# A change to a kernel

A Trainium2 kernel in Tile for eight cores. Each change is traced through the code before it is run; then its result is given, and at the end why.

## The inputs

From the reference program:

~~~python
kernel_name = 'mk_cond_resid_d1_seqx_r2_324d77'
_drawn_inputs = setup_float32
def setup_float32(seed: int=0):
    np.random.seed(seed)
    _w = jnp.asarray
    def _rec_inputs():
        import jax
        import jax.numpy as jnp
        _rk = jax.random.key(0)
        x = 7.22e-05 + 1 * jax.random.normal(jax.random.fold_in(_rk, 1), (16, 512, 1024), jnp.float32)
        _lenS = 512 - jax.random.randint(jax.random.fold_in(_rk, 7), (16,), 0, max(1, 512 // 4) + 1, jnp.int32)
        _lenS2 = 512 - jax.random.randint(jax.random.fold_in(_rk, 8), (16,), 0, max(1, 512 // 4) + 1, jnp.int32)
        cond_2048 = jax.random.bernoulli(jax.random.fold_in(_rk, 11), 0.5063, (16, 1024)).astype(jnp.float32)
        return (x, cond_2048)
    x, cond_2048 = _rec_inputs()
    def _L0_cond_setup():
        import jax, jax.numpy as jnp
        import numpy as np
        NH = 8
        NEG = -1e+30
        key = jax.random.key(0)
        k1, k2, k3, k4 = jax.random.split(key, 4)
        B, D, T = (4, 512, 1024)
        x = jax.random.normal(k1, (B, D, T), dtype=jnp.float32)
        mask = jax.random.randint(k2, (B, T), 0, 2).astype(jnp.float32)
        lim = float(np.sqrt(6.0 / (D + D)))
        Wq = jax.random.uniform(k3, (D, D), dtype=jnp.float32, minval=-lim, maxval=lim)
        Wo = jax.random.uniform(k4, (D, D), dtype=jnp.float32, minval=-lim, maxval=lim)
        return {'x': x, 'mask': mask, 'Wq': Wq, 'Wo': Wo}
    _L0_cond_all = _L0_cond_setup()
    _L0_cond_in = {k: v for k, v in _L0_cond_all.items() if k in ('Wq', 'Wo')}
    del _L0_cond_all
    return {'x': x, 'cond_2048': cond_2048, 'L0_cond_Wq': _L0_cond_in['Wq'], 'L0_cond_Wo': _L0_cond_in['Wo']}
def setup_float32(seed=0):
    import zlib
    import numpy as np
    out = dict(_drawn_inputs(seed))
    spreads = {}
    factors = {}
    for name, (base, spread) in spreads.items():
        noise = np.random.default_rng([zlib.crc32(name.encode()), seed]).standard_normal(out[name].shape)
        drawn = base * np.exp(spread * noise) if base else spread * noise
        out[name] = jnp.asarray(drawn.astype(out[name].dtype))
    for name, factor in factors.items():
        out[name] = (out[name] * factor).astype(out[name].dtype)
    return out
def setup_inputs():
    return {k: jnp.asarray(v).astype(jnp.bfloat16) for k, v in setup_float32(0).items()}
~~~

## The kernel

This version passes the check below.

~~~python
import numpy as np
from concourse import mybir
from concourse.libnrt import get_dma_mask_from_physical, logical_to_physical_core_id
BF = mybir.dt.bfloat16
F16 = mybir.dt.float16
F32 = mybir.dt.float32
I32 = mybir.dt.int32
U16 = mybir.dt.uint16
U32 = mybir.dt.uint32
AF = mybir.ActivationFunctionType
ALU = mybir.AluOpType
AX = mybir.AxisListType
ET = mybir.EngineType
NB = 2
H = 8
DK = 64
D = 512
T = 1024
NS = 576
NSG = 641
MCOL = NSG
UCOL = 0
SCALE = 0.125
QC = [[(0, 192), (192, 256), (448, 128)], [(0, 192), (192, 192), (384, 192)]]
TC = [[(0, 304), (304, 464), (768, 256)], [(0, 304), (304, 352), (656, 368)]]
TG = [[306, 468, 258], [306, 354, 372]]
NSW = 128
def input_shard_spec():
    return {
        "x": (("core_a", "core_b", "hbm"), None, None),
        "cond_2048": (("core_a", "core_b", "hbm"), None),
    }
def _consts():
    p = np.arange(128)
    cols = {}
    parts = []
    at = 0
    def put(name, a):
        nonlocal at
        a = np.asarray(a, dtype=np.float32)
        cols[name] = (at, at + a.shape[1])
        parts.append(a)
        at += a.shape[1]
    put("ident", np.eye(128))
    put("upper", (p[:, None] < p[None, :]))
    put("half", np.stack([np.broadcast_to(((p % 16) // 8 == h)[None, :], (128, 128)) for h in range(2)], 1).reshape(128, 256))
    put("sel", np.stack([(p[:, None] == 2 * np.arange(64)[None, :] + h) for h in range(2)], 1).reshape(128, 128))
    put("iota16", np.broadcast_to(np.arange(16)[None], (128, 16)))
    ic = np.concatenate([np.arange(36), np.arange(32, 36), [0]])
    put("iotac", np.broadcast_to(ic[None], (128, 41)))
    put("tval", p[:, None] * 8 + np.arange(8)[None])
    put("slot", np.stack([p, 128 + p, 256 + p, 384 + p, 512 + p % 64], 1))
    return np.concatenate(parts, 1).astype(np.float16), cols
def kernel(tc, ins, outs):
    nc = tc.nc
    out = outs[0]
    x_in, m_in, wq_in, wo_in = ins["x"], ins["cond_2048"], ins["L0_cond_Wq"], ins["L0_cond_Wo"]
    carr, cc_cols = _consts()
    ctab = nc.inline_tensor(carr)
    from contextlib import ExitStack
    es = ExitStack()
    with es:
        recvp = es.enter_context(tc.sbuf_pool(name="recv", bufs=1))
        cp = es.enter_context(tc.sbuf_pool(name="const", bufs=1))
        wp = es.enter_context(tc.sbuf_pool(name="work", bufs=1))
        xp = es.enter_context(tc.sbuf_pool(name="xi", bufs=5))
        bp = es.enter_context(tc.sbuf_pool(name="batch", bufs=2))
        pp = es.enter_context(tc.sbuf_pool(name="probs", bufs=4))
        ps_s = es.enter_context(tc.psum_pool(name="ps_s", bufs=2))
        ps_v = es.enter_context(tc.psum_pool(name="ps_v", bufs=2))
        ps_m = es.enter_context(tc.psum_pool(name="ps_m", bufs=2))
        NCH = NB * 6
        w0, w1, w2 = (2 * t for _, t in TC[0])
        early = [recvp.tile([128, 7 * (w0 + w1)], BF, name=f"early{pr}") for pr in range(2)]
        late = [recvp.tile([128, 7 * w2], BF, name=f"late{pr}") for pr in range(2)]
        next0 = [recvp.tile([128, 7 * 2 * TC[1][0][1]], BF, name=f"next{pr}") for pr in range(2)]
        def slots(tile, at, w):
            return tile[:, 7 * at:7 * (at + w)].rearrange("p (r w) -> p r w", r=7)
        recv = [slots(early[pr], 0, w0) for pr in range(2)] + [slots(early[pr], w0, w1) for pr in range(2)] + [slots(late[pr], 0, w2) for pr in range(2)]
        recv += [slots(next0[pr], 0, 2 * TC[1][0][1]) for pr in range(2)]
        n1, n2 = (2 * TC[1][c][1] for c in (1, 2))
        recv += [slots(early[pr], 0, n1) for pr in range(2)] + [slots(early[pr], n1, n2) for pr in range(2)]
        mk = cp.tile([128, NB, 8], BF, name="mk")
        ct = cp.tile([128, carr.shape[1]], F16, name="ct")
        xs = [wp.tile([128, 4, T], BF, name=f"x{b}") for b in range(NB)]
        wq = xp.tile([128, 4, D], BF, name="wq", tag="xi")
        wo = xp.tile([128, 4, D], BF, name="wo", tag="xi")
        with tc.manual_schedule(engines={ET.SP}):
            nc.sync.dma_start(out=mk[:], in_=m_in.rearrange("b (p j) -> p b j", j=8))
            nc.sync.dma_start(out=ct[:], in_=ctab[:, :])
            for pr in range(2):
                nc.sync.dma_start(out=xs[0][:, 2 * pr:2 * pr + 2], in_=x_in[0, 256 * pr:256 * (pr + 1), :].rearrange("(a p) t -> p a t", p=128))
                nc.sync.dma_start(out=wq[:, :, 256 * pr:256 * pr + 256], in_=wq_in.rearrange("(a p) i -> p a i", p=128)[:, :, 256 * pr:256 * pr + 256])
            for pr in range(2):
                nc.sync.dma_start(out=xs[1][:, 2 * pr:2 * pr + 2], in_=x_in[1, 256 * pr:256 * (pr + 1), :].rearrange("(a p) t -> p a t", p=128))
            nc.sync.dma_start(out=wo[:], in_=wo_in.rearrange("(a p) i -> p a i", p=128))
        def cst(name, lo=0, hi=None):
            a, b = cc_cols[name]
            return ct[:, a + lo:(b if hi is None else a + hi)]
        junk = cp.tile([128, 128], BF, name="junk")
        nc.vector.memset(junk[:].bitcast(U32), 0)
        one8 = cp.tile([128, 8], F32, name="one8")
        nc.vector.memset(one8[:], 1.0)
        onem = cp.tile([128, 128], F16, name="onem")
        nc.vector.memset(onem[:], 1.0)
        ident = cp.tile([128, 128], BF, name="ident")
        wqT = cp.tile([128, 4, D], BF, name="wqT")
        woT = cp.tile([128, 4, D], BF, name="woT")
        V = [wp.tile([128, 5, 4, 130], BF, name=f"V{b}") for b in range(NB)]
        qT = [wp.tile([128, 4, NS], BF, name=f"qT{b}") for b in range(NB)]
        oc = [wp.tile([128, 2, NS + 1, 2], BF, name=f"oc{b}") for b in range(NB)]
        def clear_pads(b):
            nc.gpsimd.memset(V[b][:, 4].rearrange("p a b -> p (a b)").bitcast(U32), 0)
        def warm(n):
            for _ in range(n):
                wt = ps_v.tile([128, 512], F32, name="wt", tag="pv")
                nc.tensor.matmul(wt[:], lhsT=junk[:, 0:128], rhs=junk[:].unsqueeze(1).to_broadcast([128, 4, 128]), start=True, stop=True)
        cs = cp.tile([128, NB, 8], F16, name="cs")
        rowtot = cp.tile([128, NB], F16, name="rowtot")
        offs = cp.tile([128, 2, NB], F32, name="offs")
        vi = cp.tile([128, NB, 8], I32, name="vi")
        ab = cp.tile([128, 2, NB, 8], I32, name="ab")
        abf = cp.tile([128, 2, NB, 8], F16, name="abf")
        tm = cp.tile([128, NB, 8], F16, name="tm")
        gidx = [cp.tile([128, 41], U16, name=f"gidx{b}") for b in range(NB)]
        uidx = [[cp.tile([128, -(-TG[b][c] // 16)], U16, name=f"uidx{b}_{c}") for c in range(3)] for b in range(NB)]
        valid = cp.tile([128, NB, 5], F32, name="valid")
        vm = cp.tile([128, NB, 8], F16, name="vm")
        def number_slots():
            for b in range(NB):
                nc.vector.tensor_tensor_scan(out=cs[:, b], data0=one8[:], data1=mk[:, b], initial=0.0, op0=ALU.mult, op1=ALU.add)
            nc.vector.tensor_copy(out=rowtot[:], in_=cs[:, :, 7])
            off = ps_m.tile([128, 2, NB], F32, name="off", tag="m")
            nc.tensor.matmul(off[:, 0], lhsT=cst("upper"), rhs=rowtot[:], start=True, stop=True)
            nc.tensor.matmul(off[:, 1], lhsT=onem[:], rhs=rowtot[:], start=True, stop=True)
            nc.vector.tensor_tensor(out=tm[:], in0=mk[:], in1=cst("tval").unsqueeze(1).to_broadcast([128, NB, 8]), op=ALU.mult)
            nc.vector.tensor_copy(out=ident[:], in_=cst("ident"))
            nc.vector.tensor_copy(out=offs[:], in_=off[:])
            nc.vector.scalar_tensor_tensor(out=vi[:], in0=cs[:], scalar=-1.0, in1=offs[:, 0].unsqueeze(2).to_broadcast([128, NB, 8]), op0=ALU.add, op1=ALU.add)
            nc.vector.tensor_scalar(out=ab[:, 0], in0=vi[:], scalar1=4, scalar2=None, op0=ALU.arith_shift_right)
            nc.vector.tensor_scalar(out=ab[:, 1], in0=vi[:], scalar1=15, scalar2=None, op0=ALU.bitwise_and)
            nc.vector.tensor_copy(out=abf[:], in_=ab[:])
        bmr = [cp.tile([128, 8, 8, 16], F16, name=f"bmr{b}") for b in range(NB)]
        am = [cp.tile([128, 8, 41], F16, name=f"am{b}") for b in range(NB)]
        um = [cp.tile([128, 2, 128], F16, name=f"um{b}") for b in range(NB)]
        def gather_digits(b):
            bm = cp.tile([128, 8, 16], F16, name=f"bm{b}")
            nc.vector.tensor_tensor(out=bm[:], in0=cst("iota16").unsqueeze(1).to_broadcast([128, 8, 16]), in1=abf[:, 1, b].unsqueeze(2).to_broadcast([128, 8, 16]), op=ALU.is_equal)
            nc.vector.tensor_tensor(out=am[b][:], in0=cst("iotac").unsqueeze(1).to_broadcast([128, 8, 41]), in1=abf[:, 0, b].unsqueeze(2).to_broadcast([128, 8, 41]), op=ALU.is_equal)
            nc.vector.tensor_tensor(out=bm[:], in0=bm[:], in1=tm[:, b].unsqueeze(2).to_broadcast([128, 8, 16]), op=ALU.mult)
            nc.vector.tensor_copy(out=bmr[b][:], in_=bm[:].unsqueeze(2).to_broadcast([128, 8, 8, 16]))
        def gather_index_sum(b, gp):
            for j in range(8):
                nc.tensor.matmul(gp, lhsT=bmr[b][:, j].rearrange("p a c -> p (a c)"), rhs=am[b][:, j], start=j == 0, stop=j == 7)
        def output_digits(b):
            nc.vector.scalar_tensor_tensor(out=vm[:, b], in0=vi[:, b], scalar=1.0, in1=mk[:, b], op0=ALU.add, op1=ALU.mult)
            for h in range(2):
                nc.vector.tensor_tensor(out=um[b][:, h].rearrange("p (a j) -> p a j", j=8), in0=vm[:, b].unsqueeze(1).to_broadcast([128, 16, 8]), in1=cst("half", 128 * h, 128 * h + 128).rearrange("p (a j) -> p a j", j=8), op=ALU.mult)
        def gather_index_store(b, gp):
            nc.vector.tensor_copy(out=gidx[b][:], in_=gp)
        def output_index_sum(b, up):
            for h in range(2):
                nc.tensor.matmul(up, lhsT=um[b][:, h], rhs=cst("sel", 64 * h, 64 * h + 64), start=h == 0, stop=h == 1)
        def output_index_store(b, up):
            for c in range(3):
                w = uidx[b][c].shape[1]
                lo = TC[b][c][0] // 16
                top = float(QC[b][c][0] + QC[b][c][1])
                m = min(w, 64 - lo)
                if m < w:
                    nc.vector.memset(uidx[b][c][:], 0)
                nc.vector.tensor_scalar_min(out=uidx[b][c][:, 0:m], in0=up[:, lo:lo + m], scalar1=top)
        def transpose_weight(src, dst, its, acts):
            for it in its:
                tp = ps_m.tile([128, D], BF, name="tp", tag="m")
                for ot in range(4):
                    nc.tensor.transpose(tp[:, 128 * ot:128 * (ot + 1)], src[:, ot, 128 * it:128 * (it + 1)], ident[:])
                if it in acts:
                    nc.scalar.copy(out=dst[:, it], in_=tp[:])
                else:
                    nc.vector.tensor_copy(out=dst[:, it], in_=tp[:])
        xc = [None] * NB
        xsum = [cp.tile([128, 4], F32, name=f"xsum{b}") for b in range(NB)]
        xi = {}
        def interleave(b, dt, act):
            pr, e = dt // 2, dt % 2
            if e == 0:
                xi[b, pr] = xp.tile([128, T, 2], BF, name="xi", tag="xi")
            if act:
                nc.scalar.activation(out=xi[b, pr][:, :, e], in_=xs[b][:, dt], func=AF.Copy, accum_out=xsum[b][:, dt:dt + 1])
            else:
                nc.vector.tensor_scalar(out=xi[b, pr][:, :, e], in0=xs[b][:, dt], scalar1=1.0, scalar2=None, op0=ALU.mult, op1=ALU.add, accum_out=xsum[b][:, dt:dt + 1])
        def gather_x_slot(b):
            xc[b] = bp.tile([128, 2, NSG + 1, 2], BF, name="xc")
        def gather_x(b, pr):
            nc.gpsimd.indirect_copy(
                out=xc[b][:, pr, 0:NSG, :].bitcast(U32).rearrange("p a b -> p (a b)"),
                data=xi[b, pr][:].bitcast(U32).rearrange("p a b -> p (a b)"),
                idxs=gidx[b][:, 0:41], i_know_this_is_slow=True)
        def mark_valid(b):
            nc.vector.tensor_scalar(out=valid[:, b], in0=cst("slot"), scalar1=offs[:, 1, b:b + 1], scalar2=None, op0=ALU.is_lt)
        def valid_columns(b):
            nc.gpsimd.tensor_copy(out=V[b][:, 0:4, :, 0:130:129], in_=valid[:, b, 0:4].unsqueeze(2).unsqueeze(3).to_broadcast([128, 4, 4, 2]))
            for e in range(2):
                r = slice(64 * e, 64 * e + 64)
                nc.gpsimd.tensor_copy(out=V[b][r, 4, :, 129 * e:129 * e + 1], in_=valid[r, b, 4:5].unsqueeze(1).to_broadcast([64, 4, 1]))
        def vproj(b, vp, st, dts):
            for dt in dts:
                nc.tensor.matmul(vp, lhsT=xc[b][:, dt // 2, 128 * st:128 * (st + 1), dt % 2], rhs=wqT[:, dt], start=dt == 0, stop=dt == 3)
        def vstore(b, vp, st, act):
            v3 = vp.rearrange("p (h d) -> p h d", h=4)
            vld = valid[:, b, st:st + 1]
            if st < 4:
                if act:
                    nc.scalar.activation(out=V[b][:, st, :, 1:129], in_=v3, func=AF.Copy, scale=vld)
                else:
                    nc.vector.tensor_scalar(out=V[b][:, st, :, 1:129], in0=v3, scalar1=vld, scalar2=None, op0=ALU.mult)
            else:
                for e in range(2):
                    r = slice(64 * e, 64 * e + 64)
                    nc.vector.tensor_scalar(out=V[b][r, st, :, 1 + 64 * e:65 + 64 * e], in0=v3[r, :, 64 * e:64 * e + 64], scalar1=vld[r], scalar2=None, op0=ALU.mult)
        def transpose_q(b, hp, act):
            tp = ps_m.tile([128, 640], BF, name="tq", tag="m")
            for st in range(5):
                nc.tensor.transpose(tp[:, 128 * st:128 * (st + 1)], V[b][:, st, hp, 1:129], ident[:])
            if act and hp % 2 == 0:
                nc.scalar.copy(out=qT[b][:, hp, 0:512], in_=tp[:, 0:512])
            else:
                nc.vector.tensor_copy(out=qT[b][:, hp, 0:512], in_=tp[:, 0:512])
            nc.vector.tensor_copy(out=qT[b][0:64, hp, 512:576], in_=tp[0:64, 512:576])
            nc.vector.tensor_copy(out=qT[b][64:128, hp, 512:576], in_=tp[64:128, 576:640])
        def mean_column(b):
            for pr in range(2):
                nc.vector.tensor_scalar_mul(out=xc[b][:, pr, MCOL, :], in0=xsum[b][:, 2 * pr:2 * pr + 2], scalar1=1.0 / T)
        def uniform_sum(b, qm):
            for mt in range(4):
                for dt in range(4):
                    nc.tensor.matmul(qm[:, mt:mt + 1], lhsT=wqT[:, dt, 128 * mt:128 * (mt + 1)], rhs=xc[b][:, dt // 2, MCOL, dt % 2:dt % 2 + 1], start=dt == 0, stop=dt == 3)
        def uniform_rows(s, qm):
            s.ctxT = bp.tile([128, 4, s.qn + 1], BF, name="ctxTu", tag="ctxT")
            nc.vector.tensor_copy(out=s.ctxT[:, :, UCOL], in_=qm)
        class Chunk:
            def __init__(s, b, c):
                s.b, s.c = b, c
                s.q0, s.qn = QC[b][c]
                s.nt = -(-s.qn // 128)
                s.at = [ti * (s.qn - 128) for ti in range(s.nt)]
                s.kpt = min(4, 512 // s.qn)
                s.u = 1 if c == 0 else 0
                s.P = {}
                s.g = {}
                s.y = {}
                s.ctxT = None
            def units(s):
                u = [(s, hp, k0) for hp in range(4) for k0 in range(0, 4, s.kpt)]
                u.insert(2 if s.c == 0 else 0, (s, -1, 0))
                return u
        def fill(u):
            s, hp, k0 = u
            b, q0, qn = s.b, s.q0, s.qn
            sp = ps_s.tile([128, 2, 512], F32, name="s", tag="s")
            if hp < 0:
                for h, e in ((0, 0), (2, 1), (1, 0), (3, 1), (2, 0), (0, 1), (3, 0), (1, 1)):
                    r = slice(64 * e, 64 * e + 64)
                    nc.tensor.matmul(sp[r, h // 2, (h % 2) * qn:(h % 2 + 1) * qn], lhsT=qT[b][r, h, 512:576], rhs=qT[b][r, h, q0:q0 + qn], start=True, stop=True)
                P = pp.tile([128, 4, qn], BF, name="P4", bufs=2)
                nc.scalar.activation(out=P[:].rearrange("p (a b) q -> p a (b q)", a=2), in_=sp[:, :, 0:2 * qn], func=AF.Exp, scale=SCALE)
                s.P4 = P
            else:
                for kt in range(s.kpt):
                    for e in range(2):
                        r = slice(64 * e, 64 * e + 64)
                        nc.tensor.matmul(sp[:, e, kt * qn:(kt + 1) * qn], lhsT=qT[b][r, hp, 128 * (k0 + kt):128 * (k0 + kt + 1)], rhs=qT[b][r, hp, q0:q0 + qn], start=True, stop=True)
                P = pp.tile([128, 2, s.kpt, qn], BF, name="P", tag="P")
                nc.scalar.activation(out=P[:].rearrange("p e k q -> p e (k q)"), in_=sp[:, :, 0:s.kpt * qn], func=AF.Exp, scale=SCALE)
                s.P[hp, k0] = P
        def pv(s, hp):
            b = s.b
            o2 = ps_v.tile([128, 2, 130], F32, name="pv", tag="pv")
            s.cn = getattr(s, "cn", {})
            cn = s.cn[hp] = bp.tile([128, 2, 2, DK], BF, name="cn")
            rc = bp.tile([128, 2, 2], F32, name="rc")
            nt, w = s.nt, 128
            for ti in range(nt):
                o = s.at[ti]
                for e in range(2):
                    for kt in range(5):
                        src = s.P[hp, kt // s.kpt * s.kpt][:, e, kt % s.kpt, o:o + w] if kt < 4 else s.P4[:, hp, o:o + w]
                        nc.tensor.matmul(o2[0:w, ti, 65 * e:65 * e + 65], lhsT=src, rhs=V[b][:, kt, hp, 65 * e:65 * e + 65], start=kt == 0, stop=kt == 4)
            nc.vector.reciprocal(rc[0:w, 0:nt], o2[0:w, 0:nt, 0:130:129])
            nc.vector.tensor_tensor(out=cn[0:w, 0:nt], in0=o2[0:w, 0:nt, 1:129].rearrange("p t (e d) -> p t e d", e=2), in1=rc[0:w, 0:nt].unsqueeze(3).to_broadcast([w, nt, 2, DK]), op=ALU.mult)
        def tail(s, hp):
            if s.ctxT is None:
                s.ctxT = bp.tile([128, 4, s.qn], BF, name="ctxT", tag=f"ctxT")
            tp = ps_m.tile([128, s.qn], BF, name="tc", tag="m")
            for ti in range(s.nt):
                nc.tensor.transpose(tp[:, s.at[ti]:s.at[ti] + 128], s.cn[hp][:, ti].rearrange("p e d -> p (e d)"), ident[:])
            nc.vector.tensor_copy(out=s.ctxT[:, hp, s.u:], in_=tp[:])
        def wo_proj(s, pr):
            b, c, q0, qn = s.b, s.c, s.q0, s.qn
            t0, tw = TC[b][c]
            op = ps_m.tile([128, 2, qn + s.u], F32, name="op", tag="m")
            for e in range(2):
                for hp in range(4):
                    nc.tensor.matmul(op[:, e], lhsT=woT[:, hp, 256 * pr + 128 * e:256 * pr + 128 * e + 128], rhs=s.ctxT[:, hp], start=hp == 0, stop=hp == 3)
            nc.vector.tensor_copy(out=oc[b][:, pr, 1 + q0 - s.u:1 + q0 + qn, :].rearrange("p q e -> p e q"), in_=op[:])
            g = bp.tile([128, TG[b][c], 2], BF, name=f"g{b}{c}", tag="g", bufs=2)
            nc.gpsimd.indirect_copy(
                out=g[:].bitcast(U32).rearrange("p a b -> p (a b)"),
                data=oc[b][:, pr, 0:1 + q0 + qn].bitcast(U32).rearrange("p a b -> p (a b)"),
                idxs=uidx[b][c][:], i_know_this_is_slow=True)
            s.g[pr] = g
        def finish(s, pr, parts):
            b, c = s.b, s.c
            t0, tw = TC[b][c]
            y = s.y.get(pr)
            if y is None:
                y = s.y[pr] = bp.tile([128, 2, tw], BF, name=f"y{b}{c}", tag="y", bufs=3)
            for a in parts:
                eng = nc.vector if pr == 0 else nc.gpsimd
                eng.tensor_tensor(out=y[:, a], in0=xs[b][:, 2 * pr + a, t0:t0 + tw], in1=s.g[pr][:, 0:tw, a], op=ALU.add)
            if parts[-1] == 1:
                ship((s.b * 3 + s.c) * 2 + pr, s.b, s.c, pr, y)
        def out_view(core, b, c, pr):
            t0, tw = TC[b][c]
            return out[core * NB + b].rearrange("(a p) t -> p a t", p=128)[:, 2 * pr:2 * pr + 2, t0:t0 + tw]
        link = [None, None]
        links = es.enter_context(ExitStack())
        def open_link(n, ks):
            links.close()
            link[0] = links.enter_context(tc.collective(replica_groups=[list(range(8))], shared_outs=[recv[k] for k in ks], sems=7 * len(ks), stream=f"s{n}"))
            link[1] = ks[0]
        def ship(k, b, c, pr, y):
            yf = y[:].rearrange("p a t -> p (a t)")
            cc, sems = link[0], link[0].sems[7 * (k - link[1]):7 * (k - link[1]) + 7]
            for arm in tc.SwitchCoreId([ET.Pool, ET.SP], n=NSW):
                me = arm.logical % 8
                root = logical_to_physical_core_id(arm.logical - me, arm.node_id_4)
                if me == 0:
                    cc.wait_entry_barrier(synchronizes=[])
                    nc.sync.dma_start(out=out_view(0, b, c, pr), in_=y[:])
                    for r in range(1, 8):
                        ph = logical_to_physical_core_id(arm.logical + r, arm.node_id_4)
                        cc.wait_inc(sems[r - 1], bin(get_dma_mask_from_physical(ph, root)).count("1"), acquire=[recv[k][:, r - 1]])
                        nc.sync.dma_start(out=out_view(r, b, c, pr), in_=recv[k][:, r - 1].rearrange("p (a t) -> p a t", a=2))
                else:
                    mask = get_dma_mask_from_physical(int(arm) % 128, root)
                    cc.remote_dma(recv[k][:, me - 1], yf, remote_sem=sems[me - 1], pid=root % 8, routing_id=arm.pa.rid, dma_engine_mask=mask)
        with tc.manual_schedule(engines={ET.PE, ET.DVE, ET.Activation, ET.Pool}):
            clear_pads(0)
            open_link(0, range(8))
            warm(6)
            number_slots()
            warm(8)
            gather_digits(0)
            gp = ps_m.tile([128, 41], F32, name="gp", tag="m")
            gather_index_sum(0, gp[:])
            gather_index_store(0, gp[:])
            interleave(0, 0, True)
            interleave(0, 1, True)
            gather_x_slot(0)
            gather_x(0, 0)
            transpose_weight(wq, wqT, (0, 1), (1,))
            interleave(0, 2, True)
            interleave(0, 3, False)
            gather_x(0, 1)
            for b in range(NB):
                mark_valid(b)
                if b == 1:
                    clear_pads(1)
                valid_columns(b)
            warm(5)
            chunks = [Chunk(b, c) for b in range(NB) for c in range(3)]
            units = [u for s in chunks for u in s.units()]
            va = [ps_s.tile([128, 2, 512], F32, name="s", tag="s") for _ in range(2)]
            vps = [va[st // 2][:, st % 2] for st in range(4)]
            gather_digits(1)
            for b in range(NB):
                output_digits(b)
            vproj(0, vps[0], 0, (0, 1))
            transpose_weight(wq, wqT, (2,), (2,))
            vproj(0, vps[1], 1, (0, 1))
            transpose_weight(wq, wqT, (3,), ())
            v4 = ps_m.tile([128, D], F32, name="vp", tag="m")
            vps.append(v4[:])
            for st in range(2, 5):
                vproj(0, vps[st], st, (0, 1))
            misc = ps_v.tile([128, 256], F32, name="misc", tag="pv")
            gp, ups, qmp = misc[:, 0:41], [misc[:, 64 + 64 * b:128 + 64 * b] for b in range(NB)], misc[:, 192:196]
            gather_index_sum(1, gp)
            interleave(1, 0, True)
            interleave(1, 1, False)
            gather_index_store(1, gp)
            mean_column(0)
            gather_x_slot(1)
            gather_x(1, 0)
            interleave(1, 2, True)
            interleave(1, 3, False)
            gather_x(1, 1)
            for st in range(5):
                vproj(0, vps[st], st, (2, 3))
            for b in range(NB):
                output_index_sum(b, ups[b])
            uniform_sum(0, qmp)
            for st in range(5):
                vstore(0, vps[st], st, st in (0, 2, 3))
            vq = ps_v.tile([128, 512], F32, name="vq", tag="pv")
            vproj(1, vq[:], 0, (0, 1))
            extra = {}
            def place(i, f):
                extra.setdefault(i, []).append(f)
            for hp in range(4):
                transpose_q(0, hp, True)
            uniform_rows(chunks[0], qmp)
            for b in range(NB):
                output_index_store(b, ups[b])
            fill(units[0])
            vproj(1, vq[:], 0, (2, 3))
            vstore(1, vq[:], 0, False)
            def vpiece(st):
                vp = ps_m.tile([128, D], F32, name="vp", tag="m")
                vproj(1, vp[:], st, range(4))
                vstore(1, vp[:], st, False)
            def uniform1():
                qp = ps_m.tile([128, 8], F32, name="qp", tag="m")
                uniform_sum(1, qp[:, 0:4])
                uniform_rows(chunks[3], qp[:, 0:4])
            place(1, lambda: transpose_weight(wo, woT, (0, 1), ()))
            place(3, lambda: transpose_weight(wo, woT, (2, 3), ()))
            for st in range(1, 5):
                place(5 + 2 * st, lambda st=st: vpiece(st))
            place(5, lambda: mean_column(1))
            for hp, at in enumerate((20, 22, 22, 23)):
                place(at, lambda hp=hp: transpose_q(1, hp, False))
            place(25, uniform1)
            later, after = {}, {}
            done = set()
            for i, (s, hp, k0) in enumerate(units):
                if 0 < i + 1 < len(units):
                    fill(units[i + 1])
                for f in extra.pop(i, []):
                    f()
                for f in after.pop(i, []):
                    f()
                for f in later.pop(i, []):
                    f()
                if hp >= 0 and k0 + s.kpt >= 4:
                    ok = max(i, units.index((s, -1, 0)))
                    after.setdefault(ok + 1, []).append(lambda s=s, h=hp: pv(s, h))
                    later.setdefault(ok + 3, []).append(lambda s=s, h=hp: tail(s, h))
                    if hp == 3:
                        later.setdefault(ok + 4, []).append(lambda s=s: wo_proj(s, 0))
                        later.setdefault(ok + 4, []).append(lambda s=s: wo_proj(s, 1))
                        later.setdefault(ok + 5, []).append(lambda s=s: finish(s, 0, (0,)))
                        later.setdefault(ok + 6, []).append(lambda s=s: finish(s, 0, (1,)))
                        later.setdefault(ok + 6, []).append(lambda s=s: finish(s, 1, (0, 1)))
                        if s.b == 1 and s.c < 2:
                            later.setdefault(ok + 7, []).append(lambda k=8 + 2 * s.c: open_link(k, (k, k + 1)))
            for i in sorted(after):
                for f in after[i]:
                    f()
            for i in sorted(later):
                for f in later[i]:
                    f()
~~~

## The check

Each version is built for the chip and then run in the instruction-level simulator with its race detector on. The run must end, and the outputs must be finite and agree with the reference within bounds. A version can fail by a data race, a semaphore race, a deadlock, NaN or inf, wrong values, a read of memory that it has not written, or a refusal by the build. The simulator fills memory that was never written with NaN and refuses most reads of bytes that still belong to an earlier tile. Tile gives a tile its slot at its first write; tiles of one tag take their slots in the order in which the code first writes them, while other ready work may be reordered; a deadlock over slots is found when the kernel is built.

## Change 1, to the kernel above

~~~diff
--- before.py
+++ after.py
@@ -427,38 +427,34 @@
                 uniform_rows(chunks[3], qp[:, 0:4])
             place(1, lambda: transpose_weight(wo, woT, (0, 1), ()))
             place(3, lambda: transpose_weight(wo, woT, (2, 3), ()))
-            for st in range(1, 5):
-                place(5 + 2 * st, lambda st=st: vpiece(st))
+            for st, at in zip(range(1, 5), (11, 13, 15, 19)):
+                place(at, lambda st=st: vpiece(st))
             place(5, lambda: mean_column(1))
             for hp, at in enumerate((20, 22, 22, 23)):
                 place(at, lambda hp=hp: transpose_q(1, hp, False))
             place(25, uniform1)
-            later, after = {}, {}
+            first, soon, after, later = {}, {}, {}, {}
             done = set()
             for i, (s, hp, k0) in enumerate(units):
-                if 0 < i + 1 < len(units):
+                for f in first.pop(i, []):
+                    f()
+                if i + 1 < len(units):
                     fill(units[i + 1])
-                for f in extra.pop(i, []):
-                    f()
-                for f in after.pop(i, []):
-                    f()
-                for f in later.pop(i, []):
+                for f in soon.pop(i, []) + extra.pop(i, []) + after.pop(i, []) + later.pop(i, []):
                     f()
                 if hp >= 0 and k0 + s.kpt >= 4:
                     ok = max(i, units.index((s, -1, 0)))
                     after.setdefault(ok + 1, []).append(lambda s=s, h=hp: pv(s, h))
-                    later.setdefault(ok + 3, []).append(lambda s=s, h=hp: tail(s, h))
-                    if hp == 3:
-                        later.setdefault(ok + 4, []).append(lambda s=s: wo_proj(s, 0))
-                        later.setdefault(ok + 4, []).append(lambda s=s: wo_proj(s, 1))
-                        later.setdefault(ok + 5, []).append(lambda s=s: finish(s, 0, (0,)))
-                        later.setdefault(ok + 6, []).append(lambda s=s: finish(s, 0, (1,)))
-                        later.setdefault(ok + 6, []).append(lambda s=s: finish(s, 1, (0, 1)))
-                        if s.b == 1 and s.c < 2:
-                            later.setdefault(ok + 7, []).append(lambda k=8 + 2 * s.c: open_link(k, (k, k + 1)))
-            for i in sorted(after):
-                for f in after[i]:
+                    if hp < 3:
+                        later.setdefault(ok + 3, []).append(lambda s=s, h=hp: tail(s, h))
+                        continue
+                    first.setdefault(ok + 2, []).append(lambda s=s: tail(s, 3))
+                    soon.setdefault(ok + 2, []).append(lambda s=s: wo_proj(s, 0))
+                    soon.setdefault(ok + 2, []).append(lambda s=s: wo_proj(s, 1))
+                    soon.setdefault(ok + 3, []).append(lambda s=s: finish(s, 0, (0, 1)))
+                    soon.setdefault(ok + 3, []).append(lambda s=s: finish(s, 1, (0, 1)))
+                    if s.b == 1 and s.c < 2:
+                        later.setdefault(ok + 4, []).append(lambda k=8 + 2 * s.c: open_link(k, (k, k + 1)))
+            for i in sorted({*first, *soon, *after, *later}):
+                for f in after.get(i, []) + first.get(i, []) + soon.get(i, []) + later.get(i, []):
                     f()
-            for i in sorted(later):
-                for f in later[i]:
-                    f()
~~~

### Trace

1. The diff, hunk by hunk.
   - `vpiece` trips move from 7, 9, 11, 13 to 11, 13, 15, 19 (ps_m tag "m", V[1]).
   - `later, after` become `first, soon, after, later`. Each trip now runs first, fill, soon, extra, after, later.
   - `0 < i + 1` is dropped from the fill condition.
   - `pv` stays at ok+1, and `tail` for hp<3 stays at ok+3 in `later`.
   - `tail` for hp=3 moves to `first[ok+2]`. `wo_proj` moves from `later[ok+4]` to `soon[ok+2]`. `finish` moves to `soon[ok+3]`, with both parts of pr 0 in one call. `open_link` moves from ok+7 to ok+4. These touch tags ctxT, cn, m, g, y and the link semaphores.
   - The closing drain becomes a single loop over the sorted trips.

2. Unit numbering. `s.kpt = min(4, 512 // s.qn)` gives 2 for qn 192 and 256, and 4 for qn 128. The last chunk of batch 0 is `(448, 128)`.
   - Chunk 0: units 0..8, with P4 at 2.
   - Chunk 1: units 9..17, with P4 at 9.
   - Chunk 2: units 18..22, with P4 at 18 and hp 0..3 at 19, 20, 21, 22.
   - Chunk 3: units 23..31, with P4 at 25.
   - Chunk 4: units 32..40. Chunk 5: units 41..49.
   There are 50 in all. Since i starts at 0, dropping `0 <` changes nothing.

3. `vpiece` moves. Does V[1] exist before its readers? `vpiece(4)` runs at trip 19 in `extra`. The first `transpose_q(1, 0)` is at 20 and reads V[1][:, 0..4]. The first fill for batch 1 is `fill(units[23])` at trip 22, and its hp 0 was transposed at 20. `fill(units[25])`, the P4 unit over all four heads, runs at trip 24, after `transpose_q(1, 3)` at 23. At trip 11 the inputs xc[1] and wqT already exist. This closes on `(11, 13, 15, 19)` against `(20, 22, 22, 23)`.

4. Chunk 0 under the new order. Heads complete at i = 1, 4, 6, 8, with ok = 2, 4, 6, 8.
   - `pv`: trips 3, 5, 7, 9.
   - Tails 0..2: `later` at 5, 7, 9.
   - Tail 3: `first[10]`. Both `wo_proj` calls: `soon[10]`. Finish: 11.
   All four ctxT columns are written by code before `wo_proj` at 10. Column UCOL comes from `uniform_rows`, before the loop. Within trip 10, first precedes soon, so this chunk is sound.

5. Chunk 1. Heads complete at 11, 13, 15, 17. `pv` is at 12, 14, 16, 18, tails 0..2 at 14, 16, 18, tail 3 at `first[19]`, `wo_proj` at `soon[19]`, finish at 20. Tail 2 at 18 precedes 19. With two units per head, the gap from head 2 to head 3 is 2, so tail 2 falls at ok3+1 and `wo_proj` at ok3+2.

6. Chunk 2 has one unit per head, so that gap shrinks to 1. Does tail 2 still come before `wo_proj`?
   - hp0: i=19, pv 20, tail `later[22]`.
   - hp1: i=20, pv 21, tail `later[23]`.
   - hp2: i=21, pv 22, tail `later[24]`.
   - hp3: i=22, pv 23, tail `first[24]`, `wo_proj` `soon[24]`, finish `soon[25]`.
   Trip 24 therefore runs `first` (tail 3), `fill(units[25])`, then `soon.pop(i, []) + extra.pop(i, []) + after.pop(i, []) + later.pop(i, [])`. Both `wo_proj` calls are emitted ahead of tail 2.

7. What does `wo_proj` read there? It runs `for hp in range(4)` with `rhs=s.ctxT[:, hp]`, so hp=2 reads ctxT[:, 2, 0:128]. The only writer of that column for chunk 2 is tail 2's `nc.vector.tensor_copy(out=s.ctxT[:, hp, s.u:], in_=tp[:])`, which is emitted later in the same trip. Chunk 2 has u = 0 and gets no `uniform_rows`, so no other line fills it. Dependencies come from the order in which accesses are traced: the read finds no writer, and the later copy becomes a write after the read. The PE and DVE are inside `tc.manual_schedule`, and nothing printed would move tail 2 forward.

8. Which bytes are there? Tag "ctxT" in `bp` has two slots. First writes in order are chunk 0 (`ctxTu`, 4 × 193 bf16), chunk 1 (4 × 256), then chunk 2 (4 × 128) in chunk 0's slot. Chunk 2's tile got that slot at tail 0, trip 22. Column 2 covers elements 256..383 of the tile, and chunk 0's tile covered 772 elements there. So these bytes hold chunk 0's context: they still belong to an earlier tile and are unwritten by the new one. The simulator refuses such a read. Finite wrong values would be the second symptom on a machine without that check.

9. Could a slot cycle be found at build before that?
   - cn has two slots. pv 2 at `after[22]` takes hp0's slot, while tail 0 is at `later[22]`. The cn write is on DVE and the releasing transposes are on PE, after pv 2's matmuls. Those matmuls need o2 in ps_v, not cn, so PE reaches tail 0 and DVE proceeds.
   - pv 3 at 23 takes hp1's slot, released by tail 1 at `later[23]` in the same way. Tail 3 at `first[24]` comes after that.
   - Tail 2's cn is held only until `later[24]`; the next cn is chunk 3's pv 0 at trip 26.
   - `op` and `tp` use the two ps_m slots, and each is drained by a DVE copy emitted right after its matmuls.
   No cycle closes.

10. g and y. Each chunk makes two g tiles, and both are read by `finish` one trip after `wo_proj`. Chunk 2 takes them at 24, after chunk 1's finish at 20. y has three slots; each is released by its ship, and ships stay in code order. The add operands and shapes are unchanged.

11. Links. Chunk 3 ends at i=31: finish 34, `open_link(8)` at `later[35]`. Chunk 4's ships, k=8 and 9, are at 43; `open_link(10)` follows at 44. Chunk 5 ends at 49: pv 50, tail 2 `later[50]`, tail 3 and `wo_proj` at 51, finish 52. The drain visits 50, 51, 52 with after, first, soon, later at each, so its order is right. Each link opens after the previous link's last ship and before its own.

12. Weighing. Only chunk 2 is broken, but it is broken on every core and every schedule that keeps the printed order: `wo_proj` at `soon[24]` reads ctxT column 2 before tail 2 at `later[24]` writes it. It precedes any later link effect. No race arises from it, because the later write is ordered behind the read. The forecast is a refused read of bytes still belonging to the earlier ctxT tile, with wrong values ranked second.

Verdict before the run: it reads memory that it has not written, or goes out of bounds (chance of passing: 3 in 100).

### Result

The version read memory that it had not written, or went out of bounds.

~~~text
concourse.bass_interp.WorkerFailure: Worker process crashed during simulation: 2 (exit code 1), 7 (exit code 1), 8 (exit code 1)
Worker 2 raised RuntimeError: Attempt to read data for sbuf tensor ctxT_2521 (id: 119) accessed memory that's potentially conflicting with
- ctxTu_420 (line 240, id: 63)
(The other workers' errors are in this exception's `raised`, and on stderr.)
~~~

## Trying a fix

Steps 6 to 8 found it: `ctxT_2521` (id 119) is chunk 2's tile, and `ctxTu_420` (line 240, id 63) is chunk 0's, whose bytes still fill head 2's columns. Tail 2 needs to precede `wo_proj`; `first[ok + 3]` puts it ahead of tail 3.

~~~diff
--- before.py
+++ after.py
@@ -447,5 +447,5 @@
                     after.setdefault(ok + 1, []).append(lambda s=s, h=hp: pv(s, h))
                     if hp < 3:
-                        later.setdefault(ok + 3, []).append(lambda s=s, h=hp: tail(s, h))
+                        first.setdefault(ok + 3, []).append(lambda s=s, h=hp: tail(s, h))
                         continue
                     first.setdefault(ok + 2, []).append(lambda s=s: tail(s, 3))
~~~

At trip 24 `first` runs tail 2, then tail 3, and `soon` runs both projections, so all four heads are written. Every tail still follows its `pv`, at `after[ok + 1]`, and frees `cn` before the second `pv` after it. In the drain, trip 50 runs `after` before `first`. The ps_m tiles are drained where they are made. The remaining risk is a hidden fault in the earlier shipments or links, which the crash may have preceded; it looks small. Chance of passing: 90 in 100.

The patched version passed the check.

The run confirms that head 2's context is written before both projections read it; the patched version was not run on a chip. The patch cures the fault. It moves tails 0 to 2 of the chunks ahead of the trip's `fill`, except chunk 5's tail 2, which runs in the drain where there is no `fill`; chunk 2's tail 2 alone needed to move. Putting `wo_proj` at `later[ok + 2]` would also mend it by the code's order, which was not run.

## Why change 1 failed

The rule is that every column of `ctxT` must be written, in code order, before `wo_proj` reads it; it comes from the loop over four heads in `wo_proj` and from the refused read. Before change 1, `wo_proj` stood at `later[ok + 4]`, trip 26 for chunk 2, behind tail 2 at 24 and tail 3 at 25. By the code's order, a chip would multiply stale context for head 2 into chunk 2's output (not run).

The trace in hindsight. The forecast was right. Steps 6 to 8 decided it. The message settles that a refused read comes first. The patched version keeps the `vpiece` moves, the earlier `open_link` and the merged drain, so the check accepts those of steps 3 and 11 together with the patch.

To carry over. When stages of a software pipeline are moved to earlier trips, recompute producer and consumer trips for every chunk, above all the one with the fewest units per head, including the order of the lists inside one trip.
